# A change to a kernel

A Trainium2 kernel in raw Bass. Each change is traced through the code before it is run; then its result is given, and at the end why.

## The inputs

From the reference program:

~~~python
kernel_name = 'mk_dlrm_tower_d1_rec_r8_2dd2ba'
~~~

The reference program's inputs, by name, type and shape:

~~~text
dense_ctx: float32 [512, 16]
ids: int32 [512, 32]
tbl_0: float32 [1000, 16]
tbl_1: float32 [1250, 16]
tbl_2: float32 [125000, 16]
tbl_3: float32 [1000, 16]
tbl_4: float32 [1000, 16]
tbl_5: float32 [1000, 16]
tbl_6: float32 [1000, 16]
tbl_7: float32 [125000, 16]
tbl_8: float32 [1000, 16]
tbl_9: float32 [12500, 16]
tbl_10: float32 [12500, 16]
tbl_11: float32 [12500, 16]
tbl_12: float32 [1000, 16]
tbl_13: float32 [1000, 16]
tbl_14: float32 [1250, 16]
tbl_15: float32 [125000, 16]
tbl_16: float32 [1250, 16]
tbl_17: float32 [1250, 16]
tbl_18: float32 [1000, 16]
tbl_19: float32 [12500, 16]
tbl_20: float32 [125000, 16]
tbl_21: float32 [12500, 16]
tbl_22: float32 [1250, 16]
tbl_23: float32 [125000, 16]
tbl_24: float32 [125000, 16]
tbl_25: float32 [125000, 16]
tbl_26: float32 [1000, 16]
tbl_27: float32 [1000, 16]
tbl_28: float32 [1250, 16]
tbl_29: float32 [1000, 16]
tbl_30: float32 [1000, 16]
tbl_31: float32 [1250, 16]
W_top1: float32 [208, 512]
b_top1: float32 [512]
W_top2: float32 [512, 256]
b_top2: float32 [256]
W_top3: float32 [256, 1]
L0_rec_W0: float32 [32, 32, 64]
L0_rec_W1: float32 [32, 64, 64]
L0_rec_W2: float32 [32, 64, 64]
~~~

## The kernel

This version passes the check below.

~~~python
from contextlib import ExitStack
import concourse.bass as bass
from concourse import mybir
B, M, D, K = 512, 32, 16, 64
P = 128
NCH = B // P
GRP = 512
PAIR = 2 * GRP
COLS = P * D
NT0 = M // 2 // 4 + 1
NT = M * K // P
TG = 4
NG = NT // TG
H1, H2 = 512, 256
RING_V = 4
RING_G = 2
RING_A = 2
PHASES = [(1, 0), (1, 1), (2, 0), (2, 1)]
POOL_TILES = {(1, 0): (7, 13), (1, 1): (3, 7, 11, 14), (2, 0): (3, 7, 11, 14), (2, 1): (5, 11)}
POOL_TILES_LAST = {(1, 0): (2, 5, 8, 11, 14), (1, 1): (2, 5, 8, 11, 14), (2, 0): (2, 5, 8, 11, 14),
                   (2, 1): (3, 6, 9, 12, 14)}
GATHERS = {(2, 1): (5, 7), (1, 0): (7, 6), (1, 1): (4, 3, 0, 0), (2, 0): (0, 0, 0, 0)}
L0_PAIR0 = [((2, 1), t) for t in (0, 2, 4, 6, 8, 10)]
L0_PAIR1 = [((1, 0), t) for t in (0, 2, 4, 6, 8, 10)]
SPLIT1, SPLIT2 = ((1, 1), 11), ((1, 1), 14)
TURN, SPREAD0, SPREAD1 = ((2, 0), 3), ((2, 0), 9), ((2, 0), 11)
SUMS = {((1, 0), 5): (0, 0), ((1, 1), 3): (0, 1), ((1, 1), 7): (1, 0), ((2, 0), 6): (1, 1),
        ((2, 1), 6): (2, 0)}
SUM_BEFORE = ((1, 0), 3)
class Counts:
    def __init__(self, pool_tiles):
        self.pool_tiles = pool_tiles
        self.vector, self.pool = {}, {}
        v = g = 0
        for ph in PHASES:
            for t in range(NT):
                self.vector[ph, t], self.pool[ph, t] = v, g
                if self.by_pool(ph, t):
                    g += 1
                else:
                    v += 1
        self.vector_total, self.pool_total = v, g
    def by_pool(self, ph, t):
        return t in self.pool_tiles[ph]
    def vector_after(self, ph, t):
        return self.vector[ph, t] + (not self.by_pool(ph, t))
    def pool_after(self, ph, t):
        return self.pool[ph, t] + self.by_pool(ph, t)
BODY, END = Counts(POOL_TILES), Counts(POOL_TILES_LAST)
VN, GN = BODY.vector_total, BODY.pool_total
AN = 2 * NT0
assert VN % RING_V == 0 and GN % RING_G == 0 and AN % RING_A == 0
assert sum(map(sum, GATHERS.values())) == M
def cin_tower(nc, ids, tables, spread, w0, w0_t, w0_diag, w0_mh, w0_hm, w1, w2, w_top1, b_top1,
              w_top2, b_top2, w_top3, dense_t, out):
    f32, bf16, i32 = mybir.dt.float32, mybir.dt.bfloat16, mybir.dt.int32
    ALU, ACT, AX = mybir.AluOpType, mybir.ActivationFunctionType, mybir.AxisListType
    ctx = ExitStack()
    with ctx:
        def sb(name, shape, dt=f32):
            return ctx.enter_context(nc.sbuf_tensor(name, shape, dt))
        def ps(name, shape, dt=f32):
            return ctx.enter_context(nc.psum_tensor(name, shape, dt))
        def sem(name):
            return ctx.enter_context(nc.semaphore(name))
        x0_dram = nc.dram_tensor("x0_dram", (NCH, 2, M, PAIR), f32, kind="Internal").ap()
        x0b = sb("x0b", [P, 2, NT, PAIR])
        w1_sb = sb("w1_sb", [P, NT, K])
        w2_sb = sb("w2_sb", [P, NT, K])
        w0_sb = sb("w0_sb", [P, NT0, K])
        spread_sb = sb("spread_sb", [P, NT0 + 1, P], bf16)
        ids_all = sb("ids_all", [P, NCH, M], i32)
        ids_sb = sb("ids_sb", [P, M], i32)
        rows = sb("rows", [P, M, D])
        parts = sb("parts", [P, D, 4, M], bf16)
        parts_t = sb("parts_t", [P, COLS], bf16)
        x0_rows = sb("x0_rows", [2 * M, PAIR])
        x_pool = sb("x_pool", [P, 2, PAIR])
        z_v = sb("z_v", [P, RING_V, PAIR])
        z_g = sb("z_g", [P, RING_G, PAIR])
        z_a = sb("z_a", [P, RING_A, PAIR])
        act_sb = sb("act_sb", [P, 2, GRP])
        d_sums = sb("d_sums", [P, 3, B])
        d_part = sb("d_part", [P, P])
        b1_sb = sb("b1_sb", [P, H1 // P])
        b2_sb = sb("b2_sb", [P, H2 // P])
        early = x0b[:, 1, :, :].rearrange("p t c -> p (t c)")
        w0_all = early[0:M, 0:M * K]
        w0_all_t = early[0:M, M * K:2 * M * K]
        w0_sum = early[0:M, 2 * M * K:2 * M * K + K]
        w0_twice = early[0:M, 2 * M * K + K:2 * M * K + 2 * K]
        w0_add = early[:, 2 * M * K + 2 * K:2 * M * K + 2 * K + (NT0 - 1) * K].rearrange("p (t k) -> p t k", k=K)
        late = x0b[:, 0, :, :].rearrange("p t c -> p (t c)")
        wt1_z = late[:, 0:3 * H1].rearrange("p (l n) -> p l n", l=3)
        wt1_d = late[0:D, 2048:2048 + H1]
        dense_sb = late[0:D, 2560:2560 + B]
        wt2 = late[:, 3072:4096].rearrange("p (t n) -> p t n", n=H2)
        wt3 = late[:, 4096:4098]
        h1 = late[:, 5120:5120 + H1 // P * B].rearrange("p (t c) -> p t c", c=B)
        h2 = late[:, 7168:7168 + H2 // P * B].rearrange("p (t c) -> p t c", c=B)
        y_sb = late[0:1, 8192:8192 + B]
        acc = ps("acc", [P, 2, GRP])
        x_ps = ps("x_ps", [P, 2, PAIR])
        q_ps = ps("q_ps", [P, PAIR])
        turned = q_ps[:, :].bitcast(bf16)
        ids_in, ids_ready = sem("ids_in"), sem("ids_ready")
        consts_in, w0_in, w1_in, w2_in, top_in = (sem(n) for n in ("consts_in", "w0_in", "w1_in", "w2_in", "top_in"))
        zero_done, w0_step, w0_ready = sem("zero_done"), sem("w0_step"), sem("w0_ready")
        gathered = sem("gathered")
        part0_done, rest1_done, part1_done = sem("part0_done"), sem("rest1_done"), sem("part1_done")
        split_done = sem("split_done")
        turn_done, parts_t_done = sem("turn_done"), sem("parts_t_done")
        spread_done, x0_rows_done = sem("spread_done"), sem("x0_rows_done")
        x0_stored = [sem(f"x0_stored_{p}") for p in range(2)]
        x0b_in = [[sem(f"x0b_in_{p}_{g}") for g in range(NG)] for p in range(2)]
        q_ready = sem("q_ready")
        z_v_made, z_g_made, z_a_made = sem("z_v_made"), sem("z_g_made"), sem("z_a_made")
        z_v_free, z_g_free, z_a_free = sem("z_v_free"), sem("z_g_free"), sem("z_a_free")
        x_ps_done = [sem(f"x_ps_done_{p}") for p in range(2)]
        x_pool_done = [sem(f"x_pool_done_{p}") for p in range(2)]
        acts_out = [sem(f"acts_out_{p}") for p in range(2)]
        acts_free = [sem(f"acts_free_{p}") for p in range(2)]
        d_part_done = sem("d_part_done")
        mlp_mm, mlp_act, y_done, y_out = sem("mlp_mm"), sem("mlp_act"), sem("y_done"), sem("y_out")
        sp_step, pool_step = sem("sp_step"), sem("pool_step")
        def q_buffer(pair, j):
            return q_ps[:, :] if (pair * NT0 + j) % 2 == 0 else x_ps[:, pair, :]
        def steps_at(hooks, ph, t):
            for at, step in hooks:
                if at == (ph, t):
                    step()
        block = ctx.enter_context(nc.Block())
        @block.sync
        def _(sp):
            def x0_round_trip(c, first):
                for p in range(2):
                    sp.wait_ge(x0_rows_done, 2 * c + p + 1)
                    sp.sem_inc(sp_step, 1)
                    sp.dma_start(x0_dram[c, p], x0_rows[M * p:M * p + M, :]).then_inc(x0_stored[p], 16)
                for p in range(2):
                    sp.wait_ge(x0_stored[p], 16 * (c + 1))
                    sp.sem_inc(sp_step, 1)
                    if first and p == 1:
                        sp.wait_ge(w0_ready, 1)
                    for g in range(NG):
                        if not first:
                            t = TG * g + TG - 1
                            sp.wait_ge(z_v_made, (c - 1) * VN + BODY.vector_after((2, p), t))
                            sp.sem_inc(sp_step, 1)
                            sp.wait_ge(z_g_made, (c - 1) * GN + BODY.pool_after((2, p), t))
                            sp.sem_inc(sp_step, 1)
                        for t in range(TG * g, TG * (g + 1)):
                            src = x0_dram[c, p, 2 * t:2 * t + 2, :]
                            src = src.rearrange("m (o n) -> m o n", o=1).to_broadcast([2, K, PAIR])
                            sp.dma_start(x0b[:, p, t, :], src).then_inc(x0b_in[p][g], 16)
            sp.dma_start(ids_all[:, :, :], ids.rearrange("(c p) f -> p c f", p=P)).then_inc(ids_in, 16)
            x0_round_trip(0, True)
            with sp.Fori(0, NCH - 1) as c:
                x0_round_trip(c + 1, False)
            sp.wait_ge(z_v_made, (NCH - 1) * VN + END.vector_after((2, 0), NT - 1))
            sp.wait_ge(z_g_made, (NCH - 1) * GN + END.pool_after((2, 0), NT - 1))
            z_rows = w_top1[0:3 * K, :].rearrange("(l k) n -> k l n", k=K)
            sp.dma_start(wt1_z[0:K, :, :], z_rows).then_inc(top_in, 16)
            sp.dma_start(wt1_z[K:P, :, :], z_rows).then_inc(top_in, 16)
            sp.dma_start(wt1_d, w_top1[3 * K:3 * K + D, :]).then_inc(top_in, 16)
            sp.dma_start(dense_sb, dense_t).then_inc(top_in, 16)
            sp.dma_start(wt2, w_top2.rearrange("(t p) n -> p t n", p=P)).then_inc(top_in, 16)
            sp.dma_start(wt3, w_top3).then_inc(top_in, 16)
            sp.wait_ge(y_done, 1)
            sp.dma_start(out.rearrange("b o -> o b"), y_sb).then_inc(y_out, 16)
            sp.wait_ge(y_out, 16)
        @block.gpsimd
        def _(pool):
            def start_gathers(c):
                if isinstance(c, int) and c == 0:
                    pool.wait_ge(ids_in, 16)
                    pool.tensor_copy(ids_sb[:, :], ids_all[:, 0, :]).then_inc(ids_ready, 1)
                    pool.wait_ge(ids_ready, 1)
                    return
                pool.wait_ge(gathered, 16 * M * c)
                pool.tensor_copy(ids_sb[:, :], ids_all[:, bass.ds(c, 1), :].rearrange("p c f -> p (c f)"))\
                    .then_inc(ids_ready, 1)
                pool.wait_ge(ids_ready, c + 1)
                pool.sem_inc(pool_step, 1)
                pool.wait_ge(split_done, c)
                pool.sem_inc(pool_step, 1)
            def gather(f):
                pool.indirect_dma_start(rows[:, f, :], None, tables[f],
                                        bass.IndirectOffsetOnAxis(ids_sb[:, f:f + 1], 0)).then_inc(gathered, 16)
            def phase(ph, c, count, field):
                layer, p = ph
                for n, t in enumerate(count.pool_tiles[ph]):
                    if field is not None:
                        for _ in range(GATHERS[ph][n]):
                            gather(field)
                            field += 1
                    if n == 0:
                        pool.wait_ge(x_pool_done[p], 2 * c + layer)
                    pool.wait_ge(x0b_in[p][t // TG], 16 * TG * (c + 1))
                    k = count.pool[ph, t]
                    pool.wait_ge(z_g_free, c * GN + k + 1)
                    pool.tensor_tensor(z_g[:, k % RING_G, :], x_pool[:, p, :], x0b[:, p, t, :],
                                       ALU.mult).then_inc(z_g_made, 1)
                return field
            def from_layer1(c, count, field):
                for ph in PHASES[:3]:
                    field = phase(ph, c, count, field)
            start_gathers(0)
            for f in range(M):
                gather(f)
            start_gathers(1)
            early_fields = sum(GATHERS[2, 1])
            for f in range(early_fields):
                gather(f)
            from_layer1(0, BODY, early_fields)
            with pool.Fori(1, NCH - 1) as c:
                start_gathers(c + 1)
                field = phase((2, 1), c - 1, BODY, 0)
                from_layer1(c, BODY, field)
            phase((2, 1), NCH - 2, BODY, None)
            from_layer1(NCH - 1, END, None)
            phase((2, 1), NCH - 1, END, None)
        @block.scalar
        def _(act):
            act.dma_start(spread_sb[:, :, :], spread.rearrange("t k p -> k t p")).then_inc(consts_in, 16)
            act.dma_start(w0_sb[:, 0:NT0 - 1, :], w0_mh.rearrange("(t p) k -> p t k", p=P)).then_inc(w0_in, 16)
            act.dma_start(w0_add, w0_hm.rearrange("(t p) k -> p t k", p=P)).then_inc(w0_in, 16)
            act.dma_start(w0_all, w0.rearrange("m h k -> m (h k)")).then_inc(w0_in, 16)
            act.dma_start(w0_all_t, w0_t.rearrange("m h k -> m (h k)")).then_inc(w0_in, 16)
            act.dma_start(w0_twice, w0_diag).then_inc(w0_in, 16)
            act.dma_start(w1_sb[:, :, :], w1.rearrange("(t p) k -> p t k", p=P)).then_inc(w1_in, 16)
            act.dma_start(w2_sb[:, :, :], w2.rearrange("(t p) k -> p t k", p=P)).then_inc(w2_in, 16)
            act.dma_start(b1_sb[:, :], b_top1).then_inc(consts_in, 16)
            act.dma_start(b2_sb[:, :], b_top2).then_inc(consts_in, 16)
            def part0(c):
                act.wait_ge(gathered, 16 * M * (c + 1))
                act.activation(parts[:, :, 0, :].rearrange("p d m -> p m d"), rows[:, :, :],
                               ACT.Copy).then_inc(part0_done, 1)
            def part1(c):
                act.wait_ge(rest1_done, c + 1)
                act.activation(parts[:, :, 1, :].rearrange("p d m -> p m d"), rows[:, :, :],
                               ACT.Copy).then_inc(part1_done, 1)
            def turn(c):
                act.wait_ge(turn_done, c + 1)
                act.activation(parts_t[:, :], turned, ACT.Copy).then_inc(parts_t_done, 1)
            def spread_half(c, p):
                act.wait_ge(spread_done, 2 * c + p + 1)
                act.activation(x0_rows[M * p:M * p + M, :], q_ps[0:M, :], ACT.Copy).then_inc(x0_rows_done, 1)
            def squares(c, p):
                for t in range(NT0):
                    n = p * NT0 + t
                    act.wait_ge(q_ready, c * AN + n + 1)
                    act.wait_ge(z_a_free, c * AN + n + 1)
                    act.activation(z_a[:, n % RING_A, :], q_buffer(p, t), ACT.Square).then_inc(z_a_made, 1)
            def evict(layer, p, c, base=None, count=None):
                if layer == 0:
                    act.wait_ge(z_a_free, RING_A + c * AN + (p + 1) * NT0)
                else:
                    act.wait_ge(z_v_free, RING_V + c * VN + count.vector_after((layer, p), NT - 1))
                if layer < 2:
                    for dst, done in ((x_ps, x_ps_done[p]), (x_pool, x_pool_done[p])):
                        for grp in range(2):
                            for half in range(2):
                                last = act.activation(
                                    dst[half * K:(half + 1) * K, p, grp * GRP:(grp + 1) * GRP],
                                    acc[grp * K:(grp + 1) * K, p, :], ACT.Relu)
                        last.then_inc(done, 1)
                act.wait_ge(acts_free[p], 3 * c + layer + 1)
                act.activation(act_sb[:, p, :], acc[:, p, :], ACT.Relu).then_inc(acts_out[p], 1)
            act.sem_inc(acts_out[1], 1)
            part0(0)
            part1(0)
            turn(0)
            spread_half(0, 0)
            spread_half(0, 1)
            squares(0, 0)
            evict(0, 0, 0)
            def chunk(c, count, last):
                squares(c, 1)
                evict(0, 1, c)
                evict(1, 0, c, count=count)
                if not last:
                    part0(c + 1)
                    part1(c + 1)
                evict(1, 1, c, count=count)
                if not last:
                    turn(c + 1)
                    spread_half(c + 1, 0)
                    spread_half(c + 1, 1)
                evict(2, 0, c, count=count)
                if not last:
                    squares(c + 1, 0)
                    evict(0, 0, c + 1)
                evict(2, 1, c, count=count)
            with act.Fori(0, NCH - 1) as c:
                chunk(c, BODY, False)
            chunk(NCH - 1, END, True)
            act.wait_ge(consts_in, 48)
            for n in range(H1 // P):
                act.wait_ge(mlp_mm, n + 1)
                act.activation(h1[:, n, :], x_ps[:, n // 2, (n % 2) * GRP:(n % 2 + 1) * GRP], ACT.Relu,
                               bias=b1_sb[:, n:n + 1]).then_inc(mlp_act, 1)
            for n in range(H2 // P):
                act.wait_ge(mlp_mm, H1 // P + n + 1)
                act.activation(h2[:, n, :], q_ps[:, n * GRP:(n + 1) * GRP], ACT.Relu,
                               bias=b2_sb[:, n:n + 1]).then_inc(mlp_act, 1)
            act.wait_ge(mlp_mm, (H1 + H2) // P + 1)
            act.activation(y_sb, acc[0:1, 0, :], ACT.Copy).then_inc(y_done, 1)
        @block.vector
        def _(dve):
            dve.memset(parts[:, :, 3, :], 0.0).then_inc(zero_done, 1)
            dve.memset(w0_sb[:, NT0 - 1, :], 0.0).then_inc(zero_done, 1)
            for p in range(2):
                dve.sem_inc(acts_free[p], 1)
            dve.wait_ge(w0_in, 80)
            w0_pairs = w0_sb[:, 0:NT0 - 1, :]
            dve.tensor_tensor(w0_pairs, w0_pairs, w0_add, ALU.add).then_inc(w0_step, 1)
            dve.tensor_tensor(w0_all, w0_all, w0_all_t, ALU.add).then_inc(w0_step, 1)
            dve.wait_ge(w0_step, 2)
            dve.tensor_scalar(w0_pairs, w0_pairs, 0.5, None, ALU.mult).then_inc(w0_step, 1)
            dve.tensor_reduce(w0_sum, w0_all.rearrange("m (h k) -> m k h", k=K), AX.X, ALU.add).then_inc(w0_step, 1)
            dve.tensor_scalar(w0_twice, w0_twice, 2.0, None, ALU.mult).then_inc(w0_step, 1)
            dve.wait_ge(w0_step, 5)
            twice = w0_sb[P - M:P, NT0 - 2, :]
            dve.tensor_scalar(twice, twice, 0.5, None, ALU.mult).then_inc(w0_step, 1)
            dve.wait_ge(zero_done, 2)
            dve.scalar_tensor_tensor(w0_sb[0:M, NT0 - 1, :], w0_sum, -0.5, w0_twice, ALU.mult,
                                     ALU.add).then_inc(w0_step, 1)
            dve.wait_ge(w0_step, 7)
            dve.sem_inc(w0_ready, 1)
            def split1(c):
                dve.wait_ge(part0_done, c + 1)
                dve.tensor_tensor(rows[:, :, :], rows[:, :, :], parts[:, :, 0, :].rearrange("p d m -> p m d"),
                                  ALU.subtract).then_inc(rest1_done, 1)
            def split2(c):
                dve.wait_ge(part1_done, c + 1)
                dve.tensor_tensor(parts[:, :, 2, :].rearrange("p d m -> p m d"), rows[:, :, :],
                                  parts[:, :, 1, :].rearrange("p d m -> p m d"),
                                  ALU.subtract).then_inc(split_done, 1)
            def sums(layer, p, c):
                n = 3 * c + layer
                dve.wait_ge(acts_out[p], n + 1 + p)
                src = act_sb[:, p, :].rearrange("p (d b) -> p b d", b=P)
                dst = d_sums[:, layer, bass.ds(c * P, P)]
                if p == 0:
                    dve.tensor_reduce(dst, src, AX.X, ALU.add).then_inc(acts_free[p], 1)
                    return
                if not (isinstance(n, int) and n == 0):
                    dve.wait_ge(d_part_done, n)
                dve.tensor_reduce(d_part[:, :], src, AX.X, ALU.add).then_inc(acts_free[p], 1)
                dve.wait_ge(acts_free[p], n + 2)
                dve.tensor_tensor(dst, dst, d_part[:, :], ALU.add).then_inc(d_part_done, 1)
            def chunk(c, count, first, last):
                hooks = [(at, lambda lp=lp: sums(*lp, c)) for at, lp in SUMS.items()]
                if not first:
                    hooks.append((SUM_BEFORE, lambda: sums(2, 1, c - 1)))
                if not last:
                    hooks += [(SPLIT1, lambda: split1(c + 1)), (SPLIT2, lambda: split2(c + 1))]
                for ph in PHASES:
                    layer, p = ph
                    for t in range(NT):
                        steps_at(hooks, ph, t)
                        if count.by_pool(ph, t):
                            continue
                        k = count.vector[ph, t]
                        if t == 0:
                            dve.wait_ge(x_ps_done[p], 2 * c + layer)
                        if count.vector[ph, TG * (t // TG)] == k:
                            dve.wait_ge(x0b_in[p][t // TG], 16 * TG * (c + 1))
                        dve.wait_ge(z_v_free, c * VN + k + 1)
                        dve.tensor_tensor(z_v[:, k % RING_V, :], x_ps[:, p, :], x0b[:, p, t, :],
                                          ALU.mult).then_inc(z_v_made, 1)
            split1(0)
            split2(0)
            chunk(0, BODY, True, False)
            with dve.Fori(1, NCH - 1) as c:
                chunk(c, BODY, False, False)
            chunk(NCH - 1, END, False, True)
            sums(2, 1, NCH - 1)
        @block.tensor
        def _(pe):
            pe.wait_ge(consts_in, 48)
            pe.wait_ge(zero_done, 2)
            ident = spread_sb[:, NT0, :]
            pe.sem_inc(z_v_free, RING_V)
            pe.sem_inc(z_g_free, RING_G)
            pe.sem_inc(z_a_free, RING_A)
            def turn_parts(c):
                pe.wait_ge(split_done, c + 1)
                for d in range(D):
                    last = pe.transpose(turned[:, d * P:(d + 1) * P], parts[:, d, :, :].rearrange("p k m -> p (k m)"), ident)
                last.then_inc(turn_done, 1)
            def spread_to(dst, j, p):
                for n in range(2):
                    cols = slice(p * PAIR + n * GRP, p * PAIR + (n + 1) * GRP)
                    last = pe.matmul(dst[:, n * GRP:(n + 1) * GRP], spread_sb[:, j, :], parts_t[:, cols],
                                     start=True, stop=True)
                return last
            def spread_x0(c, p):
                if p == 0:
                    pe.wait_ge(parts_t_done, c + 1)
                else:
                    pe.wait_ge(x0_rows_done, 2 * c + 1)
                spread_to(q_ps[:, :], NT0 - 1, p).then_inc(spread_done, 1)
            def multiply(w, z, p, start, stop):
                for grp in range(2):
                    last = pe.matmul(acc[grp * K:(grp + 1) * K, p, :], w, z[:, grp * GRP:(grp + 1) * GRP],
                                     start=start, stop=stop)
                return last
            def layer0_steps(c, p):
                def first():
                    if p == 0:
                        pe.wait_ge(x0_rows_done, 2 * (c + 1))
                    else:
                        pe.wait_ge(z_a_made, c * AN + NT0)
                    for j in range(2):
                        spread_to(q_buffer(p, j), j, p).then_inc(q_ready, 1)
                    pe.wait_ge(acts_out[p], 3 * c + 1 if p else 3 * c)
                def tile(t):
                    n = p * NT0 + t
                    pe.wait_ge(z_a_made, c * AN + n + 1)
                    if t + 2 < NT0:
                        spread_to(q_buffer(p, t + 2), t + 2, p).then_inc(q_ready, 1)
                    multiply(w0_sb[:, t, :], z_a[:, n % RING_A, :], p, t == 0, t == NT0 - 1).then_inc(z_a_free, 1)
                return [first] + [lambda t=t: tile(t) for t in range(NT0)]
            def chunk(c, count, last):
                hooks = list(zip(L0_PAIR1, layer0_steps(c, 1)))
                if not last:
                    hooks += [(TURN, lambda: turn_parts(c + 1)), (SPREAD0, lambda: spread_x0(c + 1, 0)),
                              (SPREAD1, lambda: spread_x0(c + 1, 1))]
                    hooks += zip(L0_PAIR0, layer0_steps(c + 1, 0))
                for ph in PHASES:
                    layer, p = ph
                    w = (w1_sb, w2_sb)[layer - 1]
                    for t in range(NT):
                        steps_at(hooks, ph, t)
                        if t == 0:
                            pe.wait_ge(acts_out[p], 3 * c + layer + p)
                        if count.by_pool(ph, t):
                            k = count.pool[ph, t]
                            pe.wait_ge(z_g_made, c * GN + k + 1)
                            z, used = z_g[:, k % RING_G, :], z_g_free
                        else:
                            k = count.vector[ph, t]
                            pe.wait_ge(z_v_made, c * VN + k + 1)
                            z, used = z_v[:, k % RING_V, :], z_v_free
                        multiply(w[:, t, :], z, p, t == 0, t == NT - 1).then_inc(used, 1)
            turn_parts(0)
            spread_x0(0, 0)
            spread_x0(0, 1)
            pe.wait_ge(w0_ready, 1)
            pe.wait_ge(x0_rows_done, 2)
            for j in range(2):
                spread_to(q_buffer(0, j), j, 0).then_inc(q_ready, 1)
            for step in layer0_steps(0, 0)[1:]:
                step()
            pe.wait_ge(w1_in, 16)
            pe.wait_ge(w2_in, 16)
            with pe.Fori(0, NCH - 1) as c:
                chunk(c, BODY, False)
            chunk(NCH - 1, END, True)
            pe.wait_ge(acts_out[0], 3 * NCH)
            pe.wait_ge(d_part_done, 3 * NCH)
            pe.wait_ge(top_in, 96)
            for n in range(H1 // P):
                dst = x_ps[:, n // 2, (n % 2) * GRP:(n % 2 + 1) * GRP]
                for l in range(3):
                    pe.matmul(dst, wt1_z[:, l, n * P:(n + 1) * P], d_sums[:, l, :], start=(l == 0), stop=False)
                pe.matmul(dst, wt1_d[:, n * P:(n + 1) * P], dense_sb, start=False, stop=True).then_inc(mlp_mm, 1)
            for n in range(H2 // P):
                for t in range(H1 // P):
                    pe.wait_ge(mlp_act, t + 1)
                    last = pe.matmul(q_ps[:, n * GRP:(n + 1) * GRP], wt2[:, t, n * P:(n + 1) * P], h1[:, t, :],
                                     start=(t == 0), stop=(t == H1 // P - 1))
                last.then_inc(mlp_mm, 1)
            for t in range(H2 // P):
                pe.wait_ge(mlp_act, H1 // P + t + 1)
                last = pe.matmul(acc[0:1, 0, :], wt3[:, t:t + 1], h2[:, t, :], start=(t == 0), stop=(t == H2 // P - 1))
            last.then_inc(mlp_mm, 1)
def kernel(**inputs):
    import ml_dtypes
    import numpy as np
    import concourse.bacc as bacc
    from concourse.bass_utils import run_bass_kernel_spmd
    nc = bacc.Bacc("TRN2", target_bir_lowering=False, num_devices=1)
    arrays = {}
    def give(name, a):
        a = np.ascontiguousarray(a)
        arrays[name] = a
        return nc.dram_tensor(name, a.shape, mybir.dt.from_np(a.dtype), kind="ExternalInput").ap()
    row = np.arange(M * M // 2)
    m, h = row % M, (row % M + row // M + 1) % M
    part_field = np.arange(P)[:, None] % M
    spread = [(part_field == m[i:i + P]) + 1 * (part_field == h[i:i + P]) for i in range(0, len(row), P)]
    spread += [part_field == np.arange(P) % M, np.eye(P)]
    spread = np.stack(spread).astype(ml_dtypes.bfloat16)
    w0 = np.asarray(inputs["L0_rec_W0"])
    args = [
        give("ids", np.asarray(inputs["ids"])),
        [give(f"tbl_{f}", np.asarray(inputs[f"tbl_{f}"])) for f in range(M)],
        give("spread", spread),
        give("w0", w0),
        give("w0_t", w0.transpose(1, 0, 2)),
        give("w0_diag", w0[np.arange(M), np.arange(M)]),
        give("w0_mh", w0[m, h]),
        give("w0_hm", w0[h, m]),
        give("w1", np.asarray(inputs["L0_rec_W1"]).reshape(M * K, K)),
        give("w2", np.asarray(inputs["L0_rec_W2"]).reshape(M * K, K)),
        give("w_top1", np.asarray(inputs["W_top1"])),
        give("b_top1", np.asarray(inputs["b_top1"]).reshape(-1, P).T),
        give("w_top2", np.asarray(inputs["W_top2"])),
        give("b_top2", np.asarray(inputs["b_top2"]).reshape(-1, P).T),
        give("w_top3", np.asarray(inputs["W_top3"]).reshape(-1, P).T),
        give("dense_t", np.asarray(inputs["dense_ctx"]).T),
        nc.dram_tensor("y", (B, 1), mybir.dt.float32, kind="ExternalOutput").ap(),
    ]
    cin_tower(nc, *args)
    got = run_bass_kernel_spmd(nc, [arrays], core_ids=[0])
    return got.results[0]["y"]
~~~

## The check

Each version is built for the chip and then run in the instruction-level simulator with its race detector on. The run must end, and the outputs must be finite and agree with the reference within bounds. A version can fail by a data race, a semaphore race, a deadlock, NaN or inf, wrong values, a read of memory that it has not written, or a refusal by the build. The simulator fills memory that was never written with NaN and refuses most reads of bytes that still belong to an earlier tile.

## Change 1, to the kernel above

~~~diff
--- before.py
+++ after.py
@@ -8,6 +8,7 @@
 PAIR = 2 * GRP
 COLS = P * D
 NT0 = M // 2 // 4 + 1
+NQ = NT0 - 1
 NT = M * K // P
 TG = 4
 NG = NT // TG
@@ -20,6 +21,7 @@
 POOL_TILES_LAST = {(1, 0): (2, 5, 8, 11, 14), (1, 1): (2, 5, 8, 11, 14), (2, 0): (2, 5, 8, 11, 14),
                    (2, 1): (3, 6, 9, 12, 14)}
 GATHERS = {(2, 1): (5, 7), (1, 0): (7, 6), (1, 1): (4, 3, 0, 0), (2, 0): (0, 0, 0, 0)}
+EARLY = 24
 L0_PAIR0 = [((2, 1), t) for t in (0, 2, 4, 6, 8, 10)]
 L0_PAIR1 = [((1, 0), t) for t in (0, 2, 4, 6, 8, 10)]
 SPLIT1, SPLIT2 = ((1, 1), 11), ((1, 1), 14)
@@ -79,9 +81,10 @@
         z_v = sb("z_v", [P, RING_V, PAIR])
         z_g = sb("z_g", [P, RING_G, PAIR])
         z_a = sb("z_a", [P, RING_A, PAIR])
-        act_sb = sb("act_sb", [P, 2, GRP])
-        d_sums = sb("d_sums", [P, 3, B])
+        x3 = sb("x3", [K, 2, PAIR])
+        features = sb("features", [P, 2, B])
         d_part = sb("d_part", [P, P])
+        wt1_b = sb("wt1_b", [P, H1])
         b1_sb = sb("b1_sb", [P, H1 // P])
         b2_sb = sb("b2_sb", [P, H2 // P])
         early = x0b[:, 1, :, :].rearrange("p t c -> p (t c)")
@@ -91,9 +94,7 @@
         w0_twice = early[0:M, 2 * M * K + K:2 * M * K + 2 * K]
         w0_add = early[:, 2 * M * K + 2 * K:2 * M * K + 2 * K + (NT0 - 1) * K].rearrange("p (t k) -> p t k", k=K)
         late = x0b[:, 0, :, :].rearrange("p t c -> p (t c)")
-        wt1_z = late[:, 0:3 * H1].rearrange("p (l n) -> p l n", l=3)
-        wt1_d = late[0:D, 2048:2048 + H1]
-        dense_sb = late[0:D, 2560:2560 + B]
+        wt1_a = late[:, 0:H1]
         wt2 = late[:, 3072:4096].rearrange("p (t n) -> p t n", n=H2)
         wt3 = late[:, 4096:4098]
         h1 = late[:, 5120:5120 + H1 // P * B].rearrange("p (t c) -> p t c", c=B)
@@ -117,14 +118,17 @@
         z_v_made, z_g_made, z_a_made = sem("z_v_made"), sem("z_g_made"), sem("z_a_made")
         z_v_free, z_g_free, z_a_free = sem("z_v_free"), sem("z_g_free"), sem("z_a_free")
         x_ps_done = [sem(f"x_ps_done_{p}") for p in range(2)]
-        x_pool_done = [sem(f"x_pool_done_{p}") for p in range(2)]
         acts_out = [sem(f"acts_out_{p}") for p in range(2)]
         acts_free = [sem(f"acts_free_{p}") for p in range(2)]
+        gathered_early = sem("gathered_early")
+        top_b_in, part2_early = sem("top_b_in"), sem("part2_early")
         d_part_done = sem("d_part_done")
         mlp_mm, mlp_act, y_done, y_out = sem("mlp_mm"), sem("mlp_act"), sem("y_done"), sem("y_out")
         sp_step, pool_step = sem("sp_step"), sem("pool_step")
         def q_buffer(pair, j):
-            return q_ps[:, :] if (pair * NT0 + j) % 2 == 0 else x_ps[:, pair, :]
+            return q_ps[:, :] if (pair * NQ + j) % 2 == 0 else x_ps[:, pair, :]
+        def all_gathered(c):
+            return 16 * M * (c + 1) - 16 * EARLY
         def steps_at(hooks, ph, t):
             for at, step in hooks:
                 if at == (ph, t):
@@ -133,11 +137,16 @@
         @block.sync
         def _(sp):
             def x0_round_trip(c, first):
-                for p in range(2):
+                def store(p):
                     sp.wait_ge(x0_rows_done, 2 * c + p + 1)
                     sp.sem_inc(sp_step, 1)
                     sp.dma_start(x0_dram[c, p], x0_rows[M * p:M * p + M, :]).then_inc(x0_stored[p], 16)
+                store(0)
+                if not first:
+                    store(1)
                 for p in range(2):
+                    if first and p == 1:
+                        store(1)
                     sp.wait_ge(x0_stored[p], 16 * (c + 1))
                     sp.sem_inc(sp_step, 1)
                     if first and p == 1:
@@ -159,11 +168,7 @@
                 x0_round_trip(c + 1, False)
             sp.wait_ge(z_v_made, (NCH - 1) * VN + END.vector_after((2, 0), NT - 1))
             sp.wait_ge(z_g_made, (NCH - 1) * GN + END.pool_after((2, 0), NT - 1))
-            z_rows = w_top1[0:3 * K, :].rearrange("(l k) n -> k l n", k=K)
-            sp.dma_start(wt1_z[0:K, :, :], z_rows).then_inc(top_in, 16)
-            sp.dma_start(wt1_z[K:P, :, :], z_rows).then_inc(top_in, 16)
-            sp.dma_start(wt1_d, w_top1[3 * K:3 * K + D, :]).then_inc(top_in, 16)
-            sp.dma_start(dense_sb, dense_t).then_inc(top_in, 16)
+            sp.dma_start(wt1_a, w_top1[0:P, :]).then_inc(top_in, 16)
             sp.dma_start(wt2, w_top2.rearrange("(t p) n -> p t n", p=P)).then_inc(top_in, 16)
             sp.dma_start(wt3, w_top3).then_inc(top_in, 16)
             sp.wait_ge(y_done, 1)
@@ -177,16 +182,16 @@
                     pool.tensor_copy(ids_sb[:, :], ids_all[:, 0, :]).then_inc(ids_ready, 1)
                     pool.wait_ge(ids_ready, 1)
                     return
-                pool.wait_ge(gathered, 16 * M * c)
+                pool.wait_ge(gathered, all_gathered(c - 1))
                 pool.tensor_copy(ids_sb[:, :], ids_all[:, bass.ds(c, 1), :].rearrange("p c f -> p (c f)"))\
                     .then_inc(ids_ready, 1)
                 pool.wait_ge(ids_ready, c + 1)
                 pool.sem_inc(pool_step, 1)
                 pool.wait_ge(split_done, c)
                 pool.sem_inc(pool_step, 1)
-            def gather(f):
+            def gather(f, done=gathered):
                 pool.indirect_dma_start(rows[:, f, :], None, tables[f],
-                                        bass.IndirectOffsetOnAxis(ids_sb[:, f:f + 1], 0)).then_inc(gathered, 16)
+                                        bass.IndirectOffsetOnAxis(ids_sb[:, f:f + 1], 0)).then_inc(done, 16)
             def phase(ph, c, count, field):
                 layer, p = ph
                 for n, t in enumerate(count.pool_tiles[ph]):
@@ -195,7 +200,7 @@
                             gather(field)
                             field += 1
                     if n == 0:
-                        pool.wait_ge(x_pool_done[p], 2 * c + layer)
+                        pool.wait_ge(acts_out[p], 3 * c + layer + p)
                     pool.wait_ge(x0b_in[p][t // TG], 16 * TG * (c + 1))
                     k = count.pool[ph, t]
                     pool.wait_ge(z_g_free, c * GN + k + 1)
@@ -207,7 +212,7 @@
                     field = phase(ph, c, count, field)
             start_gathers(0)
             for f in range(M):
-                gather(f)
+                gather(f, gathered_early if f < EARLY else gathered)
             start_gathers(1)
             early_fields = sum(GATHERS[2, 1])
             for f in range(early_fields):
@@ -230,68 +235,89 @@
             act.dma_start(w0_twice, w0_diag).then_inc(w0_in, 16)
             act.dma_start(w1_sb[:, :, :], w1.rearrange("(t p) k -> p t k", p=P)).then_inc(w1_in, 16)
             act.dma_start(w2_sb[:, :, :], w2.rearrange("(t p) k -> p t k", p=P)).then_inc(w2_in, 16)
+            act.wait_ge(zero_done, 4)
+            act.dma_start(wt1_b[0:K + D, :], w_top1[P:3 * K + D, :]).then_inc(top_b_in, 16)
+            act.dma_start(features[K:K + D, 1, :], dense_t).then_inc(top_b_in, 16)
             act.dma_start(b1_sb[:, :], b_top1).then_inc(consts_in, 16)
             act.dma_start(b2_sb[:, :], b_top2).then_inc(consts_in, 16)
-            def part0(c):
-                act.wait_ge(gathered, 16 * M * (c + 1))
-                act.activation(parts[:, :, 0, :].rearrange("p d m -> p m d"), rows[:, :, :],
+            def part0(lo=0, hi=M):
+                act.activation(parts[:, :, 0, lo:hi].rearrange("p d m -> p m d"), rows[:, lo:hi, :],
                                ACT.Copy).then_inc(part0_done, 1)
-            def part1(c):
-                act.wait_ge(rest1_done, c + 1)
-                act.activation(parts[:, :, 1, :].rearrange("p d m -> p m d"), rows[:, :, :],
+            def part1(lo=0, hi=M):
+                act.activation(parts[:, :, 1, lo:hi].rearrange("p d m -> p m d"), rows[:, lo:hi, :],
                                ACT.Copy).then_inc(part1_done, 1)
-            def turn(c):
-                act.wait_ge(turn_done, c + 1)
-                act.activation(parts_t[:, :], turned, ACT.Copy).then_inc(parts_t_done, 1)
-            def spread_half(c, p):
+            def turn(c, p):
+                act.wait_ge(turn_done, 2 * c + p + 1)
+                act.activation(parts_t[:, p * PAIR:(p + 1) * PAIR], turned[:, p * PAIR:(p + 1) * PAIR],
+                               ACT.Copy).then_inc(parts_t_done, 1)
+            def save_x0(c, p, src):
                 act.wait_ge(spread_done, 2 * c + p + 1)
-                act.activation(x0_rows[M * p:M * p + M, :], q_ps[0:M, :], ACT.Copy).then_inc(x0_rows_done, 1)
+                act.activation(x0_rows[M * p:M * p + M, :], src[0:M, :], ACT.Copy).then_inc(x0_rows_done, 1)
             def squares(c, p):
                 for t in range(NT0):
                     n = p * NT0 + t
-                    act.wait_ge(q_ready, c * AN + n + 1)
                     act.wait_ge(z_a_free, c * AN + n + 1)
-                    act.activation(z_a[:, n % RING_A, :], q_buffer(p, t), ACT.Square).then_inc(z_a_made, 1)
-            def evict(layer, p, c, base=None, count=None):
+                    if t < NQ:
+                        act.wait_ge(q_ready, (c * 2 + p) * NQ + t + 1)
+                        act.activation(z_a[:, n % RING_A, :], q_buffer(p, t), ACT.Square).then_inc(z_a_made, 1)
+                    else:
+                        act.wait_ge(x0_rows_done, 2 * c + p + 1)
+                        act.activation(z_a[0:M, n % RING_A, :], x0_rows[M * p:M * p + M, :],
+                                       ACT.Square).then_inc(z_a_made, 1)
+            def evict(layer, p, c, count=None):
                 if layer == 0:
                     act.wait_ge(z_a_free, RING_A + c * AN + (p + 1) * NT0)
                 else:
                     act.wait_ge(z_v_free, RING_V + c * VN + count.vector_after((layer, p), NT - 1))
+                def relu(dst, half):
+                    for grp in range(2):
+                        last = act.activation(dst[half * K:(half + 1) * K, p, grp * GRP:(grp + 1) * GRP],
+                                              acc[grp * K:(grp + 1) * K, p, :], ACT.Relu)
+                    return last
                 if layer < 2:
-                    for dst, done in ((x_ps, x_ps_done[p]), (x_pool, x_pool_done[p])):
-                        for grp in range(2):
-                            for half in range(2):
-                                last = act.activation(
-                                    dst[half * K:(half + 1) * K, p, grp * GRP:(grp + 1) * GRP],
-                                    acc[grp * K:(grp + 1) * K, p, :], ACT.Relu)
-                        last.then_inc(done, 1)
+                    relu(x_ps, 0)
+                    relu(x_ps, 1).then_inc(x_ps_done[p], 1)
                 act.wait_ge(acts_free[p], 3 * c + layer + 1)
-                act.activation(act_sb[:, p, :], acc[:, p, :], ACT.Relu).then_inc(acts_out[p], 1)
+                if layer < 2:
+                    relu(x_pool, 0)
+                    relu(x_pool, 1).then_inc(acts_out[p], 1)
+                else:
+                    relu(x3, 0).then_inc(acts_out[p], 1)
             act.sem_inc(acts_out[1], 1)
-            part0(0)
-            part1(0)
-            turn(0)
-            spread_half(0, 0)
-            spread_half(0, 1)
+            act.wait_ge(gathered_early, 16 * EARLY)
+            part0(0, EARLY)
+            act.wait_ge(rest1_done, 1)
+            part1(0, EARLY)
+            act.wait_ge(gathered, all_gathered(0))
+            part0(EARLY, M)
+            act.wait_ge(rest1_done, 2)
+            part1(EARLY, M)
+            turn(0, 0)
+            turn(0, 1)
+            save_x0(0, 0, x_ps[:, 1, :])
             squares(0, 0)
+            save_x0(0, 1, x_ps[:, 1, :])
             evict(0, 0, 0)
             def chunk(c, count, last):
                 squares(c, 1)
                 evict(0, 1, c)
-                evict(1, 0, c, count=count)
+                evict(1, 0, c, count)
                 if not last:
-                    part0(c + 1)
-                    part1(c + 1)
-                evict(1, 1, c, count=count)
+                    act.wait_ge(gathered, all_gathered(c + 1))
+                    part0()
+                    act.wait_ge(rest1_done, c + 3)
+                    part1()
+                evict(1, 1, c, count)
                 if not last:
-                    turn(c + 1)
-                    spread_half(c + 1, 0)
-                    spread_half(c + 1, 1)
-                evict(2, 0, c, count=count)
+                    turn(c + 1, 0)
+                    turn(c + 1, 1)
+                    save_x0(c + 1, 0, q_ps)
+                    save_x0(c + 1, 1, q_ps)
+                evict(2, 0, c, count)
                 if not last:
                     squares(c + 1, 0)
                     evict(0, 0, c + 1)
-                evict(2, 1, c, count=count)
+                evict(2, 1, c, count)
             with act.Fori(0, NCH - 1) as c:
                 chunk(c, BODY, False)
             chunk(NCH - 1, END, True)
@@ -309,7 +335,9 @@
         @block.vector
         def _(dve):
             dve.memset(parts[:, :, 3, :], 0.0).then_inc(zero_done, 1)
-            dve.memset(w0_sb[:, NT0 - 1, :], 0.0).then_inc(zero_done, 1)
+            dve.memset(w0_sb[:, NQ, :], 0.0).then_inc(zero_done, 1)
+            dve.memset(wt1_b[K:P, :], 0.0).then_inc(zero_done, 1)
+            dve.memset(features[K:P, 1, :], 0.0).then_inc(zero_done, 1)
             for p in range(2):
                 dve.sem_inc(acts_free[p], 1)
             dve.wait_ge(w0_in, 80)
@@ -328,34 +356,36 @@
                                      ALU.add).then_inc(w0_step, 1)
             dve.wait_ge(w0_step, 7)
             dve.sem_inc(w0_ready, 1)
-            def split1(c):
-                dve.wait_ge(part0_done, c + 1)
-                dve.tensor_tensor(rows[:, :, :], rows[:, :, :], parts[:, :, 0, :].rearrange("p d m -> p m d"),
+            def split1(n, lo=0, hi=M):
+                dve.wait_ge(part0_done, n)
+                dve.tensor_tensor(rows[:, lo:hi, :], rows[:, lo:hi, :],
+                                  parts[:, :, 0, lo:hi].rearrange("p d m -> p m d"),
                                   ALU.subtract).then_inc(rest1_done, 1)
-            def split2(c):
-                dve.wait_ge(part1_done, c + 1)
-                dve.tensor_tensor(parts[:, :, 2, :].rearrange("p d m -> p m d"), rows[:, :, :],
-                                  parts[:, :, 1, :].rearrange("p d m -> p m d"),
-                                  ALU.subtract).then_inc(split_done, 1)
+            def split2(n, lo=0, hi=M):
+                dve.wait_ge(part1_done, n)
+                return dve.tensor_tensor(parts[:, :, 2, lo:hi].rearrange("p d m -> p m d"), rows[:, lo:hi, :],
+                                         parts[:, :, 1, lo:hi].rearrange("p d m -> p m d"), ALU.subtract)
             def sums(layer, p, c):
                 n = 3 * c + layer
                 dve.wait_ge(acts_out[p], n + 1 + p)
-                src = act_sb[:, p, :].rearrange("p (d b) -> p b d", b=P)
-                dst = d_sums[:, layer, bass.ds(c * P, P)]
+                half = slice(K, P) if layer == 1 else slice(0, K)
+                src = x3[:, p, :] if layer == 2 else x_pool[half, p, :]
+                src = src.rearrange("p (d b) -> p b d", b=P)
+                dst = features[half, layer // 2, bass.ds(c * P, P)]
                 if p == 0:
                     dve.tensor_reduce(dst, src, AX.X, ALU.add).then_inc(acts_free[p], 1)
                     return
                 if not (isinstance(n, int) and n == 0):
                     dve.wait_ge(d_part_done, n)
-                dve.tensor_reduce(d_part[:, :], src, AX.X, ALU.add).then_inc(acts_free[p], 1)
+                dve.tensor_reduce(d_part[half, :], src, AX.X, ALU.add).then_inc(acts_free[p], 1)
                 dve.wait_ge(acts_free[p], n + 2)
-                dve.tensor_tensor(dst, dst, d_part[:, :], ALU.add).then_inc(d_part_done, 1)
+                dve.tensor_tensor(dst, dst, d_part[half, :], ALU.add).then_inc(d_part_done, 1)
             def chunk(c, count, first, last):
                 hooks = [(at, lambda lp=lp: sums(*lp, c)) for at, lp in SUMS.items()]
                 if not first:
                     hooks.append((SUM_BEFORE, lambda: sums(2, 1, c - 1)))
                 if not last:
-                    hooks += [(SPLIT1, lambda: split1(c + 1)), (SPLIT2, lambda: split2(c + 1))]
+                    hooks += [(SPLIT1, lambda: split1(c + 3)), (SPLIT2, lambda: split2(c + 3).then_inc(split_done, 1))]
                 for ph in PHASES:
                     layer, p = ph
                     for t in range(NT):
@@ -370,8 +400,10 @@
                         dve.wait_ge(z_v_free, c * VN + k + 1)
                         dve.tensor_tensor(z_v[:, k % RING_V, :], x_ps[:, p, :], x0b[:, p, t, :],
                                           ALU.mult).then_inc(z_v_made, 1)
-            split1(0)
-            split2(0)
+            split1(1, 0, EARLY)
+            split2(1, 0, EARLY).then_inc(part2_early, 1)
+            split1(2, EARLY, M)
+            split2(2, EARLY, M).then_inc(split_done, 1)
             chunk(0, BODY, True, False)
             with dve.Fori(1, NCH - 1) as c:
                 chunk(c, BODY, False, False)
@@ -387,9 +419,11 @@
             pe.sem_inc(z_a_free, RING_A)
             def turn_parts(c):
                 pe.wait_ge(split_done, c + 1)
-                for d in range(D):
-                    last = pe.transpose(turned[:, d * P:(d + 1) * P], parts[:, d, :, :].rearrange("p k m -> p (k m)"), ident)
-                last.then_inc(turn_done, 1)
+                for p in range(2):
+                    for d in range(p * D // 2, (p + 1) * D // 2):
+                        last = pe.transpose(turned[:, d * P:(d + 1) * P],
+                                            parts[:, d, :, :].rearrange("p k m -> p (k m)"), ident)
+                    last.then_inc(turn_done, 1)
             def spread_to(dst, j, p):
                 for n in range(2):
                     cols = slice(p * PAIR + n * GRP, p * PAIR + (n + 1) * GRP)
@@ -398,10 +432,10 @@
                 return last
             def spread_x0(c, p):
                 if p == 0:
-                    pe.wait_ge(parts_t_done, c + 1)
+                    pe.wait_ge(parts_t_done, 2 * c + 2)
                 else:
                     pe.wait_ge(x0_rows_done, 2 * c + 1)
-                spread_to(q_ps[:, :], NT0 - 1, p).then_inc(spread_done, 1)
+                spread_to(q_ps[:, :], NQ, p).then_inc(spread_done, 1)
             def multiply(w, z, p, start, stop):
                 for grp in range(2):
                     last = pe.matmul(acc[grp * K:(grp + 1) * K, p, :], w, z[:, grp * GRP:(grp + 1) * GRP],
@@ -419,7 +453,7 @@
                 def tile(t):
                     n = p * NT0 + t
                     pe.wait_ge(z_a_made, c * AN + n + 1)
-                    if t + 2 < NT0:
+                    if t + 2 < NQ:
                         spread_to(q_buffer(p, t + 2), t + 2, p).then_inc(q_ready, 1)
                     multiply(w0_sb[:, t, :], z_a[:, n % RING_A, :], p, t == 0, t == NT0 - 1).then_inc(z_a_free, 1)
                 return [first] + [lambda t=t: tile(t) for t in range(NT0)]
@@ -446,12 +480,14 @@
                             z, used = z_v[:, k % RING_V, :], z_v_free
                         multiply(w[:, t, :], z, p, t == 0, t == NT - 1).then_inc(used, 1)
             turn_parts(0)
-            spread_x0(0, 0)
-            spread_x0(0, 1)
-            pe.wait_ge(w0_ready, 1)
-            pe.wait_ge(x0_rows_done, 2)
+            pe.wait_ge(parts_t_done, 1)
+            spread_to(x_ps[:, 1, :], NQ, 0).then_inc(spread_done, 1)
+            pe.wait_ge(parts_t_done, 2)
             for j in range(2):
                 spread_to(q_buffer(0, j), j, 0).then_inc(q_ready, 1)
+            pe.wait_ge(x0_rows_done, 1)
+            spread_to(x_ps[:, 1, :], NQ, 1).then_inc(spread_done, 1)
+            pe.wait_ge(w0_ready, 1)
             for step in layer0_steps(0, 0)[1:]:
                 step()
             pe.wait_ge(w1_in, 16)
@@ -459,20 +495,25 @@
             with pe.Fori(0, NCH - 1) as c:
                 chunk(c, BODY, False)
             chunk(NCH - 1, END, True)
-            pe.wait_ge(acts_out[0], 3 * NCH)
+            def hidden1(n):
+                return x_ps[:, n // 2, (n % 2) * GRP:(n % 2 + 1) * GRP]
+            pe.wait_ge(top_in, 48)
+            pe.wait_ge(top_b_in, 32)
+            pe.wait_ge(d_part_done, 3 * NCH - 1)
+            for n in range(H1 // P):
+                pe.matmul(hidden1(n), wt1_a[:, n * P:(n + 1) * P], features[:, 0, :], start=True, stop=False)
             pe.wait_ge(d_part_done, 3 * NCH)
-            pe.wait_ge(top_in, 96)
             for n in range(H1 // P):
-                dst = x_ps[:, n // 2, (n % 2) * GRP:(n % 2 + 1) * GRP]
-                for l in range(3):
-                    pe.matmul(dst, wt1_z[:, l, n * P:(n + 1) * P], d_sums[:, l, :], start=(l == 0), stop=False)
-                pe.matmul(dst, wt1_d[:, n * P:(n + 1) * P], dense_sb, start=False, stop=True).then_inc(mlp_mm, 1)
-            for n in range(H2 // P):
-                for t in range(H1 // P):
-                    pe.wait_ge(mlp_act, t + 1)
+                pe.matmul(hidden1(n), wt1_b[:, n * P:(n + 1) * P], features[:, 1, :],
+                          start=False, stop=True).then_inc(mlp_mm, 1)
+            for t in range(H1 // P):
+                pe.wait_ge(mlp_act, t + 1)
+                for n in range(H2 // P):
                     last = pe.matmul(q_ps[:, n * GRP:(n + 1) * GRP], wt2[:, t, n * P:(n + 1) * P], h1[:, t, :],
                                      start=(t == 0), stop=(t == H1 // P - 1))
-                last.then_inc(mlp_mm, 1)
+                    if t == H1 // P - 1:
+                        last.then_inc(mlp_mm, 1)
+            pe.wait_ge(acts_out[0], 3 * NCH)
             for t in range(H2 // P):
                 pe.wait_ge(mlp_act, H1 // P + t + 1)
                 last = pe.matmul(acc[0:1, 0, :], wt3[:, t:t + 1], h2[:, t, :], start=(t == 0), stop=(t == H2 // P - 1))
~~~

### Trace

1. Inventory in diff order.
 - `NQ = 4`, `EARLY = 24`.
 - `act_sb` and `d_sums` go. `x3`, `features` and `wt1_b` arrive, and `late` gets `wt1_a`.
 - `x_pool_done` goes. `gathered_early`, `top_b_in` and `part2_early` arrive.
 - `q_buffer` parity now uses NQ, and `all_gathered` is new.
 - SP: the first round trip stores pair 1 later; fewer top loads.
 - Pool: `start_gathers` waits on `all_gathered(c - 1)`, the first 24 gathers count on `gathered_early`, and phases wait on `acts_out`.
 - ACT: two-part splitting at the start, `turn` by halves, `save_x0` from `x_ps[:, 1]` at the start, the fifth square from `x0_rows`, and eviction to `x_pool` or `x3`.
 - DVE: two more memsets, splits by field range, sums on halves.
 - PE: transposes signalled per half, four spreads per pair, new start order, new top MLP order.

2. Space, in bytes per partition. x0b 131072, w1 and w2 8192, w0_sb 1280, spread 1536, ids 640 and rows 2048 make 144768. parts, parts_t and x0_rows add 12288, giving 157056. x_pool 8192, z_v 16384, z_g 8192 and z_a 8192 give 198016. x3 8192, features 4096, d_part 512, wt1_b 2048 and the biases 24 give 212888. The usable 208 KiB is 212992. It fits, even with each bias padded to 32 bytes (212928).

3. Half turns. `turned[:, 0:1024]` in bf16 is 2 KiB, exactly bank 0 of `q_ps`; d = 8..15 fill the other bank. ACT copies bank 0 after `turn_done` 1 while PE writes bank 1, so there is no collision. In later chunks `spread_x0` waits for `parts_t_done` at 2c+2, so both halves have been read.

4. Splits. `part0_done` is 2 after the start and 3 after chunk 0's step, matching `split1(c + 3)` at c=0. `rest1_done` waits are 1, 2, then c+3. The ACT order part0a, part1a, part0b, part1b meets the DVE order split1a, split2a, split1b, split2b without a cycle. `part2_early` has no waiter, but the full `split_done` is posted by a later DVE instruction, so PE has what it needs.

5. Fifth square. It writes only `z_a[0:M, n % RING_A, :]`, while `multiply` reads all 128 rows. Slot 0 at n=4 was filled by n=2, and slot 1 at n=9 by n=7, so the other rows are finite. `w0_sb[:, NQ, :]` is memset and only rows 0:M are filled, so those rows contribute zero. The `x0_rows_done` wait orders the read of `x0_rows`.

6. Eviction and sums. Evict(0,0,0) needs `acts_free[0]` 1, which is the initial increment. Evict(1,0,0) needs 2, from `sums(0,0)` at (1,0),5. Evict(1,1,c) needs `sums(0,1)` at (1,1),3, and evict(2,1,c) needs `sums(1,1)` at (2,0),6. The evictions of c+1 need `sums(2,0,c)` at (2,1),6 and `sums(2,1,c)` at the next (1,0),3. No cycle appears. Pool's wait `3 * c + layer + p` is 1 for (1,0) and 2 for (1,1), the latter with the preset 1. Layer 1 reads `x_pool[64:128]` and writes `features[64:128, 0]`; input quadrants agree within each DVE instruction. Values match rows 64..127 of `w_top1`.

7. Top MLP. `wt1_b` rows 80..127 and `features[80:128, 1]` are zeroed, and `zero_done` 4 precedes the loads. `w_top1[P:208]` has 80 rows, matching. `d_part_done` 11 covers layers 0 and 1 of the last chunk, and 12 covers layer 2. The four hidden groups occupy four different banks, so one group's start does not disturb another. `top_in` 48 and `top_b_in` 32 match three and two DMAs.

8. Startup buffers on PE. After `parts_t_done` 1, PE spreads pair 0's x0 into `x_ps[:, 1, :]`. After 2 it fills `q_ps` and `x_ps[:, 0, :]`. After `x0_rows_done` 1 it spreads pair 1's x0 into `x_ps[:, 1, :]`, `spread_done` 2. ACT runs `save_x0(0, 0)`, `squares(0, 0)`, then `save_x0(0, 1, x_ps[:, 1, :])`, which reads that buffer and raises `x0_rows_done` to 2. Who writes `x_ps[:, 1, :]` next, and after which wait?

9. PE goes on with `layer0_steps(0, 0)[1:]`, whose last tile waits for `z_a_made` 5, then `w1_in` and `w2_in`, then chunk 0. The hook at (1,0),0 is `first()` with p=1: `pe.wait_ge(z_a_made, c * AN + NT0)`, again 5, followed by two spreads. `q_buffer(1, 0)` has (4+0)%2 = 0, so `q_ps`; `q_buffer(1, 1)` is `x_ps[:, 1, :]`. The `acts_out[1]` wait comes after both.
   `z_a_made` 5 is posted by the fifth square, which stands before `save_x0(0, 1)` on ACT. The removed `pe.wait_ge(x0_rows_done, 2)` has no successor on this path, since `[1:]` drops the pair 0 `first`. Weight semaphores say nothing about ACT's read. So PE's overwrite of `x_ps[:, 1, :]`, on the same banks and quadrant 0, is unordered against ACT's read. The Trainium skill, "PSUM — Partial Sum Buffer", says hardware does not arbitrate such an overlap. PE's fp32 multiply may make the usual timing benign, but it is no ordering.

10. Does this recur later? For c+1, `save_x0` reads `q_ps`, and pair 0's `first` waits for `x0_rows_done` at 2(c+2). Only the first chunk is exposed.

11. Early gathers and `ids_sb`. `all_gathered(0)` = 512 - 384 = 128, the eight late gathers. `start_gathers(1)` then overwrites `ids_sb` by `tensor_copy` before its `split_done` wait. The 24 early gathers use `ids_sb[:, f:f + 1]` and signal only `gathered_early`, which Pool never waits for. The Trainium skill, "DMA: Bandwidth & Descriptors", says DMAs on one queue need not complete in order. If the offset read counts as part of the DMA, this is a second candidate for an unordered pair. The writes to `rows` stay safe behind `split_done`.

12. SP's first round trip. `store(1)` waits for `x0_rows_done` 2, after pair 0's loads. ACT's first squares do not need those loads, so nothing blocks. Pair 1 loads still wait for `w0_ready`.

13. Weighing. Counts, space and arithmetic hold. The strongest fault is the overwrite of `x_ps[:, 1, :]` in chunk 0 against `save_x0(0, 1)`, a missing ordering, with the `ids_sb` rewrite as a second candidate. The forecast is a data race reported by the detector. The main doubt is whether the detector judges by observed time, where ACT's read would probably end first.

Verdict before the run: it fails with a data race (chance of passing: 14 in 100).

### Result

The version was refused by the build.

~~~text
AssertionError: ran out of SBUF while allocating tensor wt1_b (dt.float32[128, 512]); need 2048B, have 2016B (base=227328, top=229344)
  line 558, in kernel: cin_tower(nc, *args)
  line 87, in cin_tower: wt1_b = sb("wt1_b", [P, H1])
  line 63, in sb: return ctx.enter_context(nc.sbuf_tensor(name, shape, dt))
~~~

## Trying a fix

The message gives base=227328 and top=229344, so 2016B remain for the 2048B of `wt1_b`. Tensors up to `d_part` total 210816 bytes, so the base lies 16512 bytes above that sum; step 2's 212992 was too generous. After `wt1_b`, `b1_sb` and `b2_sb` need 64 more when padded: 96 bytes are missing. The new `x3`, `features` and `wt1_b` set this off. `x3` costs 8192 bytes everywhere but uses only partitions 0 to 63, as does `x0_rows` with 4096. Putting `x0_rows` into the upper partitions of `x3` frees 4096 and keeps the early loads. The refusal hid the missing ordering of step 9; a wait on `x0_rows_done` supplies it, and one on `gathered_early` covers step 11's candidate.

~~~diff
--- before.py
+++ after.py
@@ -77,10 +77,10 @@
         parts = sb("parts", [P, D, 4, M], bf16)
         parts_t = sb("parts_t", [P, COLS], bf16)
-        x0_rows = sb("x0_rows", [2 * M, PAIR])
+        x3 = sb("x3", [P, 2, PAIR])
+        x0_rows = x3[K:K + 2 * M, 0, :]
         x_pool = sb("x_pool", [P, 2, PAIR])
         z_v = sb("z_v", [P, RING_V, PAIR])
         z_g = sb("z_g", [P, RING_G, PAIR])
         z_a = sb("z_a", [P, RING_A, PAIR])
-        x3 = sb("x3", [K, 2, PAIR])
         features = sb("features", [P, 2, B])
         d_part = sb("d_part", [P, P])
@@ -214,4 +214,5 @@
             for f in range(M):
                 gather(f, gathered_early if f < EARLY else gathered)
+            pool.wait_ge(gathered_early, 16 * EARLY)
             start_gathers(1)
             early_fields = sum(GATHERS[2, 1])
@@ -370,5 +371,5 @@
                 dve.wait_ge(acts_out[p], n + 1 + p)
                 half = slice(K, P) if layer == 1 else slice(0, K)
-                src = x3[:, p, :] if layer == 2 else x_pool[half, p, :]
+                src = x3[half, p, :] if layer == 2 else x_pool[half, p, :]
                 src = src.rearrange("p (d b) -> p b d", b=P)
                 dst = features[half, layer // 2, bass.ds(c * P, P)]
@@ -491,4 +492,5 @@
             for step in layer0_steps(0, 0)[1:]:
                 step()
+            pe.wait_ge(x0_rows_done, 2)
             pe.wait_ge(w1_in, 16)
             pe.wait_ge(w2_in, 16)
~~~

`wt1_b` now starts at 223232 and ends at 225280, leaving 4064 bytes for the biases. `x0_rows` moves to partitions 64 to 127, with pair starts at 64 and 96, apart from the lower rows of `x3`. Neither wait closes a cycle: `spread_done` reaches 2 before PE waits, and the 24 early gathers are already issued. The remaining risk is another fault behind the refusal, such as an ordering in the new sums. A pass is likely. Chance of passing: 72 in 100.

The patched version passed the check.

The run confirms that the patched version builds and passes; it was not run on a chip. The patch cures the fault for the check and keeps the early loads. No printed run proves either added wait to be needed for the check. Room could also be made by placing `wt1_b` in `late`, at the price of its early load.

## Why change 1 failed

The deciding rule is the allocator's limit: a tensor takes its bytes per partition on all 128 partitions, however few it uses, and the exact room comes from the message. The Trainium skill's "SBUF — State Buffer" gives 224 KiB less a 16 KiB scratch, and only as "≈208 KiB". What occupies the 128 bytes beyond that scratch, and the 32 at the top, is not printed.

Before the change, `act_sb` (4096) and `d_sums` (6144) stood where `x3`, `features` and `wt1_b` (14336) now stand, so the sum through both biases was 208792.

On a chip. The build refuses this version, so no program exists and nothing reaches a chip.

The trace in hindsight. Step 2 went wrong at its close. Its sum, 212888 or 212928 with padded biases, is correct, but it took an approximate figure for an exact limit. A margin of 104 bytes, or 64 with padding, should have been left open as a build risk. Step 13's "Counts, space and arithmetic hold" repeats the error, so its forecast and the verdict, a data race, named the wrong failure. The build refused the version before any race could be looked for.

The overwrite of `x_ps[:, 1, :]` in steps 8 to 10 follows from the code, but no run showed it. In the patched version `pe.wait_ge(x0_rows_done, 2)`, ahead of the first chunk, orders the overwrite after ACT's read. The `ids_sb` candidate of step 11 is closed there too, by `pool.wait_ge(gathered_early, 16 * EARLY)` before `start_gathers(1)`. Whether the offset read of an early gather could outlast the wait on `gathered` is not shown by a printed run.

To carry over. When a change adds or enlarges SBUF tensors and the sum comes within a few hundred bytes of the approximate 208 KiB, treat the fit as unproven, because the allocator may hold back more. Count a tensor of fewer than 128 partitions at its full bytes per partition on all 128.
